# A change to a kernel

A Trainium2 kernel in raw Bass. Each change is traced through the code before it is run; then its result is given, and at the end why.

## The inputs

From the reference program:

~~~python
kernel_name = 'mk_flamingo_gated_d1_seqx_r2_0bf9e9'
~~~

The reference program's inputs, by name, type and shape:

~~~text
x: float32 [16, 256, 1024]
ctx_512: float32 [16, 256, 256]
g_xattn: float32 [1]
g_ffn: float32 [1]
L0_ffn_w_cls: float32 [64, 1024]
L0_ffn_bias: float32 [64]
L0_ffn_w_gate_up: float32 [32, 1024, 1024]
L0_ffn_w_down: float32 [32, 512, 1024]
~~~

## The kernel

This version passes the check below. Parts that the changes do not touch are left out, as marked.

~~~python
from contextlib import ExitStack
import concourse.bass as bass
from concourse import mybir
F32 = mybir.dt.float32
F16 = mybir.dt.float16
I32 = mybir.dt.int32
U32 = mybir.dt.uint32
ALU = mybir.AluOpType
ACT = mybir.ActivationFunctionType
AXX = mybir.AxisListType.X
P = 128
D = 32
G = 4
KV = 8
NH = G * KV
S = 256
T2 = S // P
H = NH * D
KB = H // P
NROUTED = 32
NALL = 64
TOPK = 8
CAP = 512
CT = CAP // P
FF = 512
FB = FF // P
ROUTE_SCALE = 1.5
LN_EPS = 1e-5
ROUTE_EPS = 1e-20
XS_SCALE = 64.0
C_SCALE = 16.0
W_SCALE = 256.0
A_SCALE = 32.0
M_SCALE = 32768.0
P_LOG = 12
NO_SLOT = float(1 << 20)
TR_P, TR_R = 12, 6
CHUNKS = FB + 2
WRING = 3
class Tally:
    def __init__(self, engine, sem, base=0):
        self.engine, self.sem, self.base, self.n = engine, sem, base, 0
    def add(self, instruction):
        instruction.then_inc(self.sem, 1)
        self.n += 1
        return self.base + self.n
    def wait(self, value=None):
        self.engine.wait_ge(self.sem, self.base + self.n if value is None else value)
    def close(self, steps):
        assert self.n == steps, (self.n, steps)
def gated_block_kernel(nc, x, ctx_512, g_xattn, g_ffn, w_cls, bias, w_gate_up, w_down, out, nb=16, ne=NROUTED):
    ntok = nb * S
    x_v = x.rearrange("b (t p) h -> b p t h", p=P)
    c_v = ctx_512.rearrange("b (t p) h -> b p t h", p=P)
# ... lines 55 to 58 left out
    pairs = nc.dram_tensor("pairs", [ntok, 2 * H], F16).ap()
    lists = nc.dram_tensor("lists", [NROUTED * CAP, 2], I32).ap()
    pairs_v = pairs.rearrange("(b t p) h -> b p t h", p=P, t=T2)
    lists_v = lists.rearrange("(e p c) w -> e p (c w)", p=P, c=CT)
    lists_all = lists.rearrange("(p a) w -> p (a w)", p=P)
    with ExitStack() as whole:
        stack = [whole]
        def sb(name, shape, dt=F32):
            return stack[-1].enter_context(nc.sbuf_tensor(name, shape, dt))
        def sem(name):
            return whole.enter_context(nc.semaphore(name))
        psum = whole.enter_context(nc.psum_tensor("psum", [P, 8, 512], F32))
        ident = sb("ident", [P, P], F16)
        wraw = sb("wraw", [P, WRING, 2048])
        wpair = sb("wpair", [P, WRING, 2, 2048], F16)
        first = ExitStack()
        stack.append(first)
        x1 = sb("x1", [P, T2, H])
        xr = sb("xr", [P, T2, H])
        xn = sb("xn", [P, T2, H])
        cx = sb("cx", [P, T2, KV, D])
        qd = sb("qd", [P, T2, NH, 3, D], F16)
        kd = sb("kd", [P, 2, T2, KV, 98], F16)
# ... lines 82 to 170 left out
        pool_order = sem("pool_order")
# ... lines 172 to 185 left out
        t_full, t_free = sem("t_full"), sem("t_free")
# ... lines 187 to 202 left out
        def fills_p(b):
            return 0 if isinstance(b, int) and b == 0 else (TR_P + TR_R) * (b - 1) + TR_P
        def fills_r(b):
            last = isinstance(b, int) and b == nb - 1
            return (TR_P + TR_R) * b + (TR_P if last else 2 * TR_P)
        def fill_q(b, kv):
            return fills_p(b) + 2 + kv + (1 if kv >= 6 else 0)
        def fill_m(b, hf):
            return fills_p(b) + (11 if hf else 8)
        def loops(eng, step):
            step(0, 0, False)
            with eng.Fori(0, (nb - 2) // 2) as i:
                step(2 * i + 1, 1, False)
                step(2 * i + 2, 0, False)
            step(nb - 1, 1, True)
        def loops2(eng, step):
            step(0, 0, False)
            with eng.Fori(0, (ne - 2) // 2) as i:
                step(2 * i + 1, 1, False)
                step(2 * i + 2, 0, False)
            step(ne - 1, 1, True)
        def is_first(b):
            return isinstance(b, int) and b == 0
        def apart(eng):
            spare = spares.setdefault(eng.engine, None) or eng.alloc_register("spare")
            if spares[eng.engine] is None:
                eng.reg_mov(spare, 0)
            spares[eng.engine] = spare
            eng.reg_add(spare, spare, 0)
        spares = {}
        block = whole.enter_context(nc.Block())
        @block.sync
        def _(sp):
            sp.dma_start(gates[:, 0:1], g_xattn.rearrange("(a b) -> a b", a=1).to_broadcast([P, 1])).then_inc(small_in, 16)
            sp.dma_start(gates[:, 1:2], g_ffn.rearrange("(a b) -> a b", a=1).to_broadcast([P, 1])).then_inc(small_in, 16)
            sp.dma_start(bias_b[:], bias.rearrange("(a b) -> a b", a=1).to_broadcast([P, NALL])).then_inc(small_in, 16)
            sp.dma_start(wcraw, w_cls).then_inc(small_in, 16)
            sp.dma_start(x1[:], x_v[0]).then_inc(x1_in, 16)
            sp.dma_start(cx[:], c_v[0].rearrange("p t (k d) -> p t k d", d=D)).then_inc(cx_in, 16)
            sp.wait_ge(consts, 1)
            sp.dma_start(lists_all, empty[:].rearrange("p a w -> p (a w)")).then_inc(lists_set, 16)
            def load_next(b):
                sp.wait_ge(qd_ready, b)
                sp.wait_ge(kd_ready, b)
                sp.dma_start(x1[:], x_v[b]).then_inc(x1_in, 16)
                sp.dma_start(cx[:], c_v[b].rearrange("p t (k d) -> p t k d", d=D)).then_inc(cx_in, 16)
            def maxima(b, par):
                for hf in range(2):
                    sp.wait_ge(x_free, fill_m(b, hf) + 1)
                    if not is_first(b) and not (isinstance(b, int) and b < 2):
                        sp.wait_ge(t_full, 16 * (b - 1))
                    hs = hf * NH // 2
                    for part in range(2):
                        sp.dma_start(qs[96 + part:97 + part, par, hs:hs + NH // 2, :],
                                     mrow[16 * part:16 * part + 16, hf, :]).then_inc(mrow_in[hf], 16)
            def store(b):
                sp.wait_ge(x2_ready, b + 1)
                sp.dma_start(o_v[b], x2[:]).then_inc(x2_out, 16)
                sp.wait_ge(xs_ready, b + 1)
                sp.dma_start(pairs_v[b], xs[:].rearrange("p t a h -> p t (a h)")).then_inc(pairs_out, 16)
            def step(b, par, last):
                if not is_first(b):
                    store(b - 1)
                    sp.wait_ge(x2_ready, b)
                sp.dma_start(xr[:], x_v[b]).then_inc(xr_in, 16)
                if not last:
                    if not (isinstance(b, int) and b == nb - 2):
                        pass
                    maxima(b + 1, 1 - par)
            load_next_limit = nb
            maxima(0, 0)
            def full_step(b, par, last):
                if not last and not (isinstance(b, int) and b >= load_next_limit - 1):
                    load_next(b + 1)
                step(b, par, last)
            loops(sp, full_step)
            store(nb - 1)
            def weights(e, i):
                r = i % WRING
                n = CHUNKS * e + i
                if not (isinstance(n, int) and n < WRING):
                    sp.wait_ge(wpair_lo, n - WRING + 1)
                if i < FB:
# ... lines 286 to 292 left out
            def get_slots(e, par):
                if not (isinstance(e, int) and e < 2):
                    sp.wait_ge(added, 16 * CT * (e - 1))
                sp.dma_start(slots[:, par].rearrange("p c w -> p (c w)"), lists_v[e]).then_inc(slots_in[par], 16)
            for i in range(WRING):
                weights(0, i)
            sp.wait_ge(lists_out, 16 * T2 * TOPK * nb)
            sp.wait_ge(stage1, 4)
            sp.wait_ge(x2_out, 16 * nb)
            sp.wait_ge(pairs_out, 16 * nb)
            get_slots(0, 0)
            def step2(e, par, last):
                if not last:
                    get_slots(e + 1, 1 - par)
                for i in range(WRING, CHUNKS):
                    weights(e, i)
                if not last:
                    for i in range(WRING):
                        weights(e + 1, i)
            loops2(sp, step2)
            sp.wait_ge(added, 16 * CT * ne)
        @block.gpsimd
        def _(pool):
            def const(ins):
                ins.then_inc(pool_order, 1)
                pool_n[0] += 1
                pool.wait_ge(pool_order, pool_n[0])
            pool_n = [0]
            const(pool.iota(empty[:], pattern=[[0, NROUTED * CT], [0, 2]], base=int(NO_SLOT), channel_multiplier=0))
            pool.memset(ident[:], 0.0).then_inc(consts, 1)
            pool.wait_ge(consts, 1)
            const(pool.affine_select(out=ident[:], in_=ident[:], compare_op=ALU.not_equal, fill=1.0, base=0,
                                     pattern=[[-1, P]], channel_multiplier=1))
            const(pool.memset(ones[:], 1.0))
            const(pool.affine_select(out=tri[:], in_=ones[:], compare_op=ALU.is_gt, fill=0.0, base=0,
                                     pattern=[[1, P]], channel_multiplier=-1))
            const(pool.iota(iota_e[:], pattern=[[1, NROUTED]], base=0, channel_multiplier=0,
                            allow_small_or_imprecise_dtypes=True))
            const(pool.iota(slot0[:], pattern=[[CAP, NROUTED]], base=-int(NO_SLOT), channel_multiplier=0,
                            allow_small_or_imprecise_dtypes=True))
            const(pool.iota(token[:], pattern=[[P, T2], [0, TOPK]], base=0, channel_multiplier=1,
                            allow_small_or_imprecise_dtypes=True))
            const(pool.memset(half[:], -0.5))
            const(pool.memset(pbias[:], P_LOG * 0.6931471805599453))
            const(pool.memset(carry[:], 0.0))
            const(pool.memset(kd[:], 1.0))
            const(pool.memset(ks[96:98, :, :, :], M_SCALE))
            pool.memset(half[:], -0.5).then_inc(consts, 1)
            pool.wait_ge(consts, 2)
            def power(which, n):
                pool.wait_ge(var_ready, n)
                pool.tensor_tensor(rstd[:, which], veps[:, which], half[:], ALU.pow).then_inc(rstd_ready, 1)
            def norm1(b):
                power(0, 1 if is_first(b) else 2 * b)
            def norm2(b, last=False):
                power(1, 2 * b + 3 - (1 if last else 0))
            def low_probs(b, kv):
                u = 16 * b + 2 * kv + 1
                pool.wait_ge(phi_ready, u + 1)
                if not (isinstance(u, int) and u < 4):
                    pool.wait_ge(v_full, 8 * b + kv - 1)
                r = (2 * kv + 1) % 4
                pool.tensor_tensor(plo[:, r], prob[:, 1], phi[:, r], ALU.subtract).then_inc(plo_pool, 1)
            def scatter(b, n0, n1):
                if n0 == 0:
                    pool.wait_ge(entry_ready, b + 1)
                    apart(pool)
                for n in range(n0, n1):
                    pool.indirect_dma_start(
                        out=lists, out_offset=bass.IndirectOffsetOnAxis(ap=dest[:, n:n + 1].bitcast(U32), axis=0),
                        in_=entry[:, n, :], in_offset=None, bounds_check=NROUTED * CAP - 1,
                        oob_is_err=False).then_inc(lists_out, 16)
            def step(b, par, last):
                if not is_first(b):
                    norm2(b - 1)
                if not last:
                    norm1(b + 1)
                for kv in range(KV):
                    low_probs(b, kv)
                    if not is_first(b) and kv >= 4:
                        scatter(b - 1, (kv - 4) * 4, (kv - 3) * 4)
            norm1(0)
            pool.wait_ge(lists_set, 16)
            loops(pool, step)
            norm2(nb - 1, True)
            scatter(nb - 1, 0, T2 * TOPK)
            pool.wait_ge(lists_out, 16 * T2 * TOPK * nb)
            pool.memset(slots[:], 0).then_inc(stage1, 1)
            pool.wait_ge(stage1, 4)
            pool.wait_ge(pairs_out, 16 * nb)
            pool.wait_ge(x2_out, 16 * nb)
            pool.memset(xg[:], 0.0).then_inc(pool_order, 1)
            pool.wait_ge(pool_order, pool_n[0] + 1)
            def gather(e, par):
                pool.wait_ge(slots_in[par], 8 * e + 16 if par == 0 else 8 * (e + 1))
                if not is_first(e):
                    pool.wait_ge(gt_full, 8 * e)
                apart(pool)
                for c in range(CT):
                    pool.indirect_dma_start(
                        out=xg[:, c].rearrange("p a h -> p (a h)"), out_offset=None, in_=pairs,
                        in_offset=bass.IndirectOffsetOnAxis(ap=slots[:, par, c, 0:1].bitcast(U32), axis=0),
                        bounds_check=ntok - 1, oob_is_err=False).then_inc(gathered, 16)
            def add(e, par):
                if not is_first(e):
                    pool.wait_ge(added, 16 * CT * e)
                for c in range(CT):
                    pool.wait_ge(y_free, 8 * e + 5 + c)
                    apart(pool)
                    pool.indirect_dma_start(
                        out=o_rows, out_offset=bass.IndirectOffsetOnAxis(ap=slots[:, par, c, 0:1].bitcast(U32), axis=0),
                        in_=ys[:, c, :], in_offset=None, bounds_check=ntok - 1, oob_is_err=False,
                        compute_op=ALU.add).then_inc(added, 16)
            def step2(e, par, last):
                if not last:
                    gather(e + 1, 1 - par)
                add(e, par)
            gather(0, 0)
            loops2(pool, step2)
            pool.wait_ge(added, 16 * CT * ne)
        @block.scalar
        def _(act):
            act.wait_ge(small_in, 64)
            act.activation(tgate[:], gates[:], ACT.Tanh).then_inc(setup_act, 1)
            act.activation(wcpair[:, 0, :], wcraw, ACT.Copy, scale=W_SCALE).then_inc(setup_act, 1)
            act.wait_ge(consts, 2)
            def hi_q(b):
                act.wait_ge(nmr_ready, 1 if is_first(b) else 2 * b)
                if not is_first(b):
                    act.wait_ge(x_full, fill_q(b - 1, KV - 1) + 1)
                for t in range(T2):
                    for c in range(2):
                        act.activation(qd[:, t, :, c, :], x1[:, t].rearrange("p (h d) -> p h d", d=D), ACT.Identity,
                                       scale=rstd[:, 0, t:t + 1], bias=nmr[:, 0, t:t + 1]).then_inc(qhi_ready, 1)
            def hi_k(b, par):
                act.wait_ge(cx_in, 16 * (b + 1))
                if not (isinstance(b, int) and b < 2):
                    act.wait_ge(v_full, 8 * (b - 1))
                for c in (0, 2):
                    act.activation(kd[:, par, :, :, c * D:(c + 1) * D], cx[:], ACT.Copy, scale=C_SCALE).then_inc(khi_ready, 1)
            def hi_x(b, last=False):
                act.wait_ge(nmr_ready, 2 * b + 3 - (1 if last else 0))
                if not is_first(b):
                    act.wait_ge(x_full, fills_r(b - 1) + 4)
                    act.wait_ge(pairs_out, 16 * b)
                for t in range(T2):
                    act.activation(xs[:, t, 0, :], x2[:, t], ACT.Identity, scale=rstd[:, 1, t:t + 1],
                                   bias=nmr[:, 1, t:t + 1]).then_inc(xhi_ready, 1)
            def k_stack(b, par):
                for u in range(2):
                    act.wait_ge(x_full, fills_p(b) + u + 1)
                    act.activation(ks[0:96, par, 4 * u:4 * u + 4, :].rearrange("p k s -> p (k s)"), ps_x16[0:96, :],
                                   ACT.Copy).then_inc(x_free, 1)
            def q_stack(b, par, kv):
                act.wait_ge(x_full, fill_q(b, kv) + 1)
                if kv == 0 and not (isinstance(b, int) and b < 2):
                    act.wait_ge(t_full, 16 * (b - 1))
                act.activation(qs[0:96, par, G * kv:G * kv + G, :].rearrange("p k s -> p (k s)"), ps_x16[0:96, :],
                               ACT.Copy).then_inc(x_free, 1)
            def m_rows(b, hf):
                act.wait_ge(x_full, fill_m(b, hf) + 1)
                if not is_first(b):
                    act.wait_ge(mrow_in[hf], 32 * b)
                act.activation(mrow[:, hf, :], ps_x16[0:32, 0:S], ACT.Copy).then_inc(x_free, 1)
            def x_stack(b):
                for u in range(4):
                    t, part = u // 2, u % 2
                    act.wait_ge(x_full, fills_r(b) + u + 1)
                    act.activation(xt[:, part, t].rearrange("p k s -> p (k s)"), ps_x16[:, :],
                                   ACT.Copy).then_inc(x_free, 1)
            def router_exp(b):
                act.wait_ge(lneg_ready, b + 1)
                for t in range(T2):
                    act.activation(lexp[:, t], lg[:, t], ACT.Exp, bias=lneg[:, t:t + 1],
                                   scale=1.0 / (XS_SCALE * W_SCALE)).then_inc(lexp_ready, 1)
            def exps(b, kv):
                for tt in range(2):
                    u = 2 * kv + tt
                    n = 16 * b + u
                    act.wait_ge(t_full, n + 1)
                    if not (isinstance(n, int) and n < 2):
                        act.wait_ge(plo_dve if tt == 0 else plo_pool, 8 * b + kv)
                    act.activation(prob[:, tt], ps_t[:, u % 2], ACT.Exp, bias=pbias[:],
                                   scale=1.0 / (XS_SCALE * C_SCALE * float(D) ** 0.5)).then_inc(t_free, 1)
# ... lines 477 to 483 left out
            def step(b, par, last):
                for kv in range(KV):
                    exps(b, kv)
                    if kv == 0 and not is_first(b):
                        hi_x(b - 1)
                    if kv == 1 and not last:
                        hi_q(b + 1)
                        hi_k(b + 1, 1 - par)
                    if kv == 1 and not is_first(b):
                        x_stack(b - 1)
                    if kv == 2 and not is_first(b):
                        router_exp(b - 1)
                    if kv == 4 and not last:
                        k_stack(b + 1, 1 - par)
                    if kv == 7 and not last:
                        m_rows(b + 1, 0)
                    if kv >= 4 and not last:
                        q_stack(b + 1, 1 - par, 2 * kv - 8)
                        q_stack(b + 1, 1 - par, 2 * kv - 7)
                if not last:
                    m_rows(b + 1, 1)
# ... lines 505 to 515 left out
            router_exp(nb - 1)
            act.wait_ge(lexp_ready, 2 * nb)
            act.activation(tgate[:, 0:1], pbias[:], ACT.Copy).then_inc(stage1, 1)
            act.wait_ge(stage1, 4)
            def split_hi(e, i):
                n = CHUNKS * e + i
                r = i % WRING
                act.wait_ge(w_in[r], 32 * (2 * e + i // WRING + 1))
                if i >= WRING:
                    act.wait_ge(gu_full, 2 * (FB * e + i - WRING + 1))
                elif not is_first(e):
                    if i == 0:
                        act.wait_ge(gu_full, 2 * FB * e)
                    else:
                        act.wait_ge(y_full, 8 * e - 8 + 4 * i)
                act.activation(wpair[:, r, 0], wraw[:, r], ACT.Copy, scale=W_SCALE).then_inc(wpair_hi, 1)
            def silu(e, j):
                n = FB * e + j
                act.wait_ge(gu_full, 2 * n + 1)
                if not (isinstance(n, int) and n < 2):
                    act.wait_ge(a32_ready, n - 1)
                act.activation(sg[:, j % 2], ps_gu[:, j % 2, 0], ACT.Silu, scale=1.0 / (XS_SCALE * W_SCALE)).then_inc(sg_ready, 1)
            def act_hi(e, j):
                n = FB * e + j
                act.wait_ge(a32_ready, n + 1)
                if not is_first(e) and j == 0:
                    act.wait_ge(y_full, 8 * e)
                act.activation(apair[:, 0, j], a32[:, j % 2], ACT.Copy).then_inc(ahi_ready, 1)
            def y_out(e, par, m):
                n, c = m // CT, m % CT
                act.wait_ge(y_full, 8 * e + m + 1)
                if not is_first(e) and n == 0 and c == 0:
                    act.wait_ge(added, 16 * CT * e)
                act.activation(ys[:, c, n * 512:(n + 1) * 512], ps_y[:, m % 2], ACT.Copy,
                               scale=slots[:, par, c, 1:2].bitcast(F32)).then_inc(y_free, 1)
            def step2(e, par, last):
                act.wait_ge(slots_in[par], 8 * e + 16 if par == 0 else 8 * (e + 1))
                for j in range(FB):
                    if j + 2 < CHUNKS:
                        split_hi(e, j + 2)
                    silu(e, j)
                    act_hi(e, j)
                for m in range(8):
                    if m == 0 and not last:
                        split_hi(e + 1, 0)
                    if m == 4 and not last:
                        split_hi(e + 1, 1)
                    y_out(e, par, m)
# ... lines 564 to 567 left out
        def _(dve):
            setup = Tally(dve, dve_order)
            def link(ins, tally):
                tally.add(ins)
                tally.wait()
            dve.wait_ge(setup_act, 2)
            dve.tensor_scalar(tg_at[:], tgate[:, 0:1], 1.0 / C_SCALE, None, ALU.mult).then_inc(setup_dve, 1)
            dve.tensor_scalar(tg_ff[:], tgate[:, 1:2], ROUTE_SCALE / (A_SCALE * W_SCALE), None, ALU.mult).then_inc(setup_dve, 1)
            dve.scalar_tensor_tensor(out=wcpair[:, 1, :], in0=wcraw, scalar=W_SCALE, in1=wcpair[:, 0, :],
                                     op0=ALU.mult, op1=ALU.subtract).then_inc(setup_dve, 1)
            for u in range(2):
                dve.wait_ge(wc_t, u + 1)
                dve.tensor_copy(wc[:, :, u, :], ps_x16[:, 0:KB * NALL].rearrange("p (k e) -> p k e", k=KB)).then_inc(setup_dve, 1)
            dve.wait_ge(consts, 2)
            dve.wait_ge(setup_dve, 5)
            def norm_stats(src, which, tally):
                for t in range(T2):
                    for c in range(2):
                        tally.add(dve.bn_stats(stats[:, which, t, c], src[:, t, 512 * c:512 * c + 512]))
                tally.wait()
                apart(dve)
                for t in range(T2):
                    tally.add(dve.bn_aggr(mv[:, which, t], stats[:, which, t]))
                tally.wait()
                scale = XS_SCALE ** -2
                dve.tensor_scalar(veps[:, which], mv[:, which, :, 1], scale, LN_EPS * scale, ALU.mult, ALU.add).then_inc(var_ready, 1)
            def norm_apply(src, which, n, tally):
                dve.wait_ge(rstd_ready, n)
                dve.scalar_tensor_tensor(out=nmr[:, which], in0=mv[:, which, :, 0], scalar=-1.0, in1=rstd[:, which],
                                         op0=ALU.mult, op1=ALU.mult).then_inc(nmr_ready, 1)
                dve.wait_ge(nmr_ready, n)
                for t in range(T2):
                    tally.add(dve.tensor_scalar(xn[:, t], src[:, t], rstd[:, which, t:t + 1], nmr[:, which, t:t + 1],
                                                ALU.mult, ALU.add))
                tally.wait()
            def stats_q(b, tally):
                dve.wait_ge(x1_in, 16 * (b + 1))
                norm_stats(x1, 0, tally)
            def low_q(b, tally):
                norm_apply(x1, 0, 1 if is_first(b) else 2 * b, tally)
                if not is_first(b):
                    dve.wait_ge(x_full, fill_q(b - 1, KV - 1) + 1)
                for t in range(T2):
                    dve.wait_ge(qhi_ready, 4 * b + 2 * t + 2)
                    ins = dve.tensor_tensor(qd[:, t, :, 2, :], xn[:, t].rearrange("p (h d) -> p h d", d=D),
                                            qd[:, t, :, 0, :], ALU.subtract)
                    if t == 0:
                        tally.add(ins)
                ins.then_inc(qd_ready, 1)
            def low_k(b, par):
                dve.wait_ge(khi_ready, 2 * b + 2)
                dve.scalar_tensor_tensor(out=kd[:, par, :, :, D:2 * D].rearrange("p t k d -> p (t k) d"),
                                         in0=cx[:].rearrange("p t k d -> p (t k) d"), scalar=C_SCALE,
                                         in1=kd[:, par, :, :, 0:D].rearrange("p t k d -> p (t k) d"),
                                         op0=ALU.mult, op1=ALU.subtract).then_inc(kd_ready, 1)
            def maxima(b, kv):
                for t in range(T2):
                    for pr in range(2):
                        n = 32 * b + 4 * kv + 2 * t + pr
                        dve.wait_ge(s_full, n + 1)
                        if kv == 0 and t == 0 and pr == 0 and not is_first(b):
                            dve.wait_ge(mpair_ready, 2 * b)
                        h = G * kv + 2 * pr
                        dve.tensor_reduce(mx[:, t, h:h + 2], ps_s[:, pr].rearrange("p (h s) -> p h s", h=2),
                                          AXX, ALU.max).then_inc(s_free, 1)
            def max_pairs(b, hf, tally):
                dve.wait_ge(s_free, 32 * b + 16 * (hf + 1))
                if not is_first(b):
                    dve.wait_ge(x_full, fill_m(b - 1, hf) + 1)
                src = mx[:, :, hf * 16:hf * 16 + 16]
                link(dve.tensor_scalar(mpair[:, hf, :, 0, :], src, -1.0 / M_SCALE, None, ALU.mult), tally)
                dve.scalar_tensor_tensor(out=mpair[:, hf, :, 1, :], in0=src, scalar=-1.0 / M_SCALE,
                                         in1=mpair[:, hf, :, 0, :], op0=ALU.mult, op1=ALU.subtract).then_inc(mpair_ready, 1)
            def low_probs(b, kv):
                u = 16 * b + 2 * kv
                dve.wait_ge(phi_ready, u + 1)
                if not (isinstance(u, int) and u < 4):
                    dve.wait_ge(v_full, 8 * b + kv - 1)
                r = (2 * kv) % 4
                dve.tensor_tensor(plo[:, r], prob[:, 0], phi[:, r], ALU.subtract).then_inc(plo_dve, 1)
            def heads_out(b, kv, tally):
                dve.wait_ge(v_full, 8 * b + kv + 1)
                link(dve.reciprocal(recip[:], ps_v[:, :, :, D]), tally)
                dve.tensor_tensor(at[:, :, G * kv:G * kv + G, :], ps_v[:, :, :, 0:D],
                                  recip[:].unsqueeze(3).to_broadcast([P, T2, G, D]), ALU.mult).then_inc(v_free, 1)
            def residual(b, tally, last=False):
                dve.wait_ge(xr_in, 16 * (b + 1))
                dve.wait_ge(v_free, 8 * (b + 1))
                if not is_first(b):
                    dve.wait_ge(x2_out, 16 * b)
                    dve.wait_ge(xs_ready, b)
                dve.scalar_tensor_tensor(out=x2[:].rearrange("p t h -> p (t h)"), in0=at[:].rearrange("p t h d -> p (t h d)"),
                                         scalar=tg_at[:], in1=xr[:].rearrange("p t h -> p (t h)"),
                                         op0=ALU.mult, op1=ALU.add).then_inc(x2_ready, 1)
                dve.wait_ge(x2_ready, b + 1)
                norm_stats(x2, 1, tally)
            def low_x(b, tally, last=False):
                norm_apply(x2, 1, 2 * b + 3 - (1 if last else 0), tally)
                for t in range(T2):
                    dve.wait_ge(xhi_ready, 2 * b + t + 1)
                    ins = dve.tensor_tensor(xs[:, t, 1], xn[:, t], xs[:, t, 0], ALU.subtract)
                    if t == 0:
                        tally.add(ins)
                ins.then_inc(xs_ready, 1)
            def bc(ap, shape):
                return ap.to_broadcast(shape)
            def router_a(b, tally):
                dve.wait_ge(x_full, fills_r(b) + 5)
                dve.tensor_reduce(lg[:], ps_x[:, 0:2 * T2 * NALL].rearrange("p (t a e) -> p t e a", t=T2, a=2),
                                  AXX, ALU.add).then_inc(x_free, 1)
                dve.wait_ge(x_free, fills_r(b) + 5)
                link(dve.tensor_reduce(lmax[:], lg[:], AXX, ALU.max), tally)
                dve.tensor_scalar(lneg[:], lmax[:], -1.0 / (XS_SCALE * W_SCALE), None, ALU.mult).then_inc(lneg_ready, 1)
            def router_b(b, tally):
                dve.wait_ge(lexp_ready, 2 * b + 2)
                link(dve.tensor_reduce(lsum[:], lexp[:], AXX, ALU.add), tally)
                link(dve.reciprocal(lrec[:], lsum[:]), tally)
                link(dve.tensor_tensor(score[:], lexp[:], bc(lrec[:].unsqueeze(2), [P, T2, NALL]), ALU.mult), tally)
                link(dve.tensor_tensor(biased[:], score[:], bc(bias_b[:].unsqueeze(1), [P, T2, NALL]), ALU.add), tally)
                apart(dve)
                for t in range(T2):
                    tally.add(dve.max(top[:, t], biased[:, t]))
                tally.wait()
                apart(dve)
                for t in range(T2):
                    tally.add(dve.max_index(topi[:, t], top[:, t], biased[:, t]))
                    tally.add(dve.match_replace(left[:, t], top[:, t], biased[:, t], -1e30))
                tally.wait()
                dve.tensor_tensor(mask[:], left[:], biased[:], ALU.not_equal).then_inc(mask_ready, 1)
                tally.add(dve.tensor_copy(topf[:], topi[:]))
                dve.wait_ge(mask_ready, b + 1)
                link(dve.tensor_tensor(wsel[:], score[:], mask[:], ALU.mult), tally)
                tally.add(dve.tensor_reduce(wsum[:, :, 0], wsel[:], AXX, ALU.add))
                tally.add(dve.tensor_reduce(wzero[:, :, 0], wsel[:, :, NROUTED:], AXX, ALU.add))
# ... lines 702 to 705 left out
                tally.wait()
                link(dve.tensor_scalar(wsum[:], wsum[:], ROUTE_EPS, None, ALU.add), tally)
                link(dve.reciprocal(wrec[:], wsum[:]), tally)
                link(dve.tensor_tensor(wzero[:], wzero[:], wrec[:], ALU.mult), tally)
                link(dve.tensor_scalar(wzero[:], wzero[:], ROUTE_SCALE, 1.0, ALU.mult, ALU.add), tally)
                link(dve.scalar_tensor_tensor(out=wfac[:, :, 0], in0=wzero[:, :, 0], scalar=tg_ff[:], in1=wrec[:, :, 0],
                                              op0=ALU.mult, op1=ALU.mult), tally)
                link(dve.tensor_tensor(coef[:], wsel[:, :, 0:NROUTED], bc(wfac[:], [P, T2, NROUTED]), ALU.mult), tally)
            def router_c(b, tally):
                dve.wait_ge(x_full, fills_r(b) + 6)
# ... lines 716 to 719 left out
                link(dve.scalar_tensor_tensor(out=place[:], in0=pos[:], scalar=float(CAP), in1=place[:],
                                              op0=ALU.is_lt, op1=ALU.mult), tally)
                for w, src in ((0, place), (1, coef)):
                    for t in range(T2):
                        tally.add(dve.tensor_tensor(pick[:, w, t], hot[:, t], bc(src[:, t].unsqueeze(1), [P, TOPK, NROUTED]), ALU.mult))
                tally.wait()
                link(dve.tensor_reduce(picked[:], pick[:].rearrange("p w t k e -> p w (t k) e"), AXX, ALU.add), tally)
                if not is_first(b):
                    dve.wait_ge(lists_out, 16 * T2 * TOPK * b)
                tally.add(dve.tensor_scalar(dest[:], picked[:, 0], NO_SLOT, None, ALU.add))
                tally.add(dve.tensor_copy(entry[:, :, 1].bitcast(F32), picked[:, 1]))
                link(dve.tensor_copy(entry[:, :, 0], token[:].rearrange("p t k -> p (t k)")), tally)
                dve.tensor_scalar(token[:], token[:], float(S), None, ALU.add).then_inc(entry_ready, 1)
                dve.wait_ge(entry_ready, b + 1)
            N_RES, N_LOWX, N_RA, N_RB, N_RC = 6, 3, 1, 21, 11
            N_R = N_RES + N_LOWX + N_RA + N_RB + N_RC
            N_P = 6 + 3 + 2
            N_V = KV
            def orders(b):
                if is_first(b):
                    return N_P
                return N_P + (N_P + N_V) + (N_P + N_V + N_R) * (b - 1)
            def step(b, par, last):
                tally = Tally(dve, dve_order, orders(b))
                for kv in range(KV):
                    if kv == 0 and not is_first(b):
                        residual(b - 1, tally)
                    low_probs(b, kv)
                    if kv == 0 and not is_first(b):
                        low_x(b - 1, tally)
                    if kv == 0 and not last:
                        stats_q(b + 1, tally)
                    if kv == 1 and not last:
                        low_q(b + 1, tally)
                        low_k(b + 1, 1 - par)
                    if kv > 0:
                        heads_out(b, kv - 1, tally)
                    if kv == 2 and not is_first(b):
                        router_a(b - 1, tally)
                    if kv == 3 and not is_first(b):
                        router_b(b - 1, tally)
                    if kv == 4 and not is_first(b):
                        router_c(b - 1, tally)
                    if kv >= 4 and not last:
                        maxima(b + 1, 2 * kv - 8)
                        maxima(b + 1, 2 * kv - 7)
                    if kv == 6 and not last:
                        max_pairs(b + 1, 0, tally)
                if not last:
                    max_pairs(b + 1, 1, tally)
                heads_out(b, KV - 1, tally)
                tally.close((0 if last else N_P) + N_V + (0 if is_first(b) else N_R))
            tally = Tally(dve, dve_order, 0)
            stats_q(0, tally)
# ... lines 774 to 790 left out
            def split_lo(e, i):
                n = CHUNKS * e + i
                r = i % WRING
                dve.wait_ge(wpair_hi, n + 1)
                dve.scalar_tensor_tensor(out=wpair[:, r, 1], in0=wraw[:, r], scalar=W_SCALE, in1=wpair[:, r, 0],
                                         op0=ALU.mult, op1=ALU.subtract).then_inc(wpair_lo, 1)
            def take_t(e, par, u):
                c, part = u // 2, u % 2
                dve.wait_ge(gt_full, 8 * e + u + 1)
                dve.tensor_copy(xgt[:, par, part, :, c * P:(c + 1) * P],
                                ps_g16[u % 2].rearrange("p (k t) -> p k t", k=KB)).then_inc(gt_free, 1)
            def gate_up(e, j):
                n = FB * e + j
                dve.wait_ge(gu_full, 2 * n + 2)
                dve.wait_ge(sg_ready, n + 1)
                if not (isinstance(n, int) and n < 2):
                    dve.wait_ge(alo_ready, n - 1)
                dve.scalar_tensor_tensor(out=a32[:, j % 2], in0=ps_gu[:, j % 2, 1],
                                         scalar=A_SCALE / (XS_SCALE * W_SCALE), in1=sg[:, j % 2],
                                         op0=ALU.mult, op1=ALU.mult).then_inc(a32_ready, 1)
            def act_lo(e, j):
                n = FB * e + j
                dve.wait_ge(ahi_ready, n + 1)
                dve.tensor_tensor(apair[:, 1, j], a32[:, j % 2], apair[:, 0, j], ALU.subtract).then_inc(alo_ready, 1)
            def step2(e, par, last):
                for j in range(FB):
                    if j + 2 < CHUNKS:
                        split_lo(e, j + 2)
                    gate_up(e, j)
                    act_lo(e, j)
                if not last:
                    for u in range(8):
                        take_t(e + 1, 1 - par, u)
                    split_lo(e + 1, 0)
                    split_lo(e + 1, 1)
# ... lines 826 to 831 left out
        def _(pe):
# ... lines 833 to 842 left out
            def take_bank(n):
                if not (isinstance(n, int) and n == 0):
                    pe.wait_ge(x_free, n)
            def k_transpose(b, par):
                pe.wait_ge(kd_ready, b + 1)
                for u in range(2):
                    take_bank(fills_p(b) + u)
                    for k in range(4):
                        for t in range(T2):
                            mm = pe.transpose(ps_x16[0:96, k * S + t * P:k * S + (t + 1) * P], kd[:, par, t, 4 * u + k, 0:96], ident[:])
                    mm.then_inc(x_full, 1)
            def q_transpose(b, kv):
                if kv == 0:
                    pe.wait_ge(qd_ready, b + 1)
                take_bank(fill_q(b, kv))
                for g in range(G):
                    for t in range(T2):
                        mm = pe.transpose(ps_x16[0:96, g * S + t * P:g * S + (t + 1) * P],
                                          qd[:, t, G * kv + g].rearrange("p c d -> p (c d)"), ident[:])
                mm.then_inc(x_full, 1)
            def m_transpose(b, hf):
                pe.wait_ge(mpair_ready, 2 * b + hf + 1)
                take_bank(fill_m(b, hf))
                for t in range(T2):
                    mm = pe.transpose(ps_x16[0:32, t * P:(t + 1) * P], mpair[:, hf, t].rearrange("p a h -> p (a h)"), ident[:])
                mm.then_inc(x_full, 1)
# ... lines 869 to 881 left out
            def scores_t(b, par, kv):
                if kv % 4 == 0:
                    pe.wait_ge(mrow_in[kv // 4], 32 * (b + 1))
                for tt in range(2):
                    n = 16 * b + 2 * kv + tt
                    if not (isinstance(n, int) and n < 2):
                        pe.wait_ge(t_free, n - 1)
                    for pr in range(2):
                        h = G * kv + 2 * pr
                        mm = pe.matmul(ps_t[:, tt, 512 * pr:512 * pr + 512], ks[0:98, par, kv, tt * P:(tt + 1) * P],
                                       qs[0:98, par, h:h + 2, :], start=True, stop=True)
                    mm.then_inc(t_full, 1)
            def values(b, par, kv):
                pe.wait_ge(plo_dve, 8 * b + kv + 1)
# ... lines 896 to 911 left out
            def x_transpose(b, us):
                for u in us:
                    t, part = u // 2, u % 2
                    if u == 0:
                        pe.wait_ge(xs_ready, b + 1)
                    take_bank(fills_r(b) + u)
                    for k in range(KB):
                        mm = pe.transpose(ps_x16[:, k * P:(k + 1) * P], xs[:, t, part, k * P:(k + 1) * P], ident[:])
                    mm.then_inc(x_full, 1)
            def logits(b):
                take_bank(fills_r(b) + 4)
                for t in range(T2):
                    for part in range(2):
                        for k in range(KB):
                            mm = pe.matmul(ps_x[:, t * 2 * NALL:(t + 1) * 2 * NALL], xt[:, part, t, k, :],
                                           wc[:, k].rearrange("p a e -> p (a e)"), start=(part == 0 and k == 0),
                                           stop=(part == 1 and k == KB - 1))
                mm.then_inc(x_full, 1)
            def counts(b):
                pe.wait_ge(mask_ready, b + 1)
                take_bank(fills_r(b) + 5)
                m0, m1 = mask[:, 0, 0:NROUTED], mask[:, 1, 0:NROUTED]
                n = NROUTED
                pe.matmul(ps_x[:, 0:n], tri[:], m0, start=True, stop=True)
                pe.matmul(ps_x[:, n:2 * n], ones[:], m0, start=True, stop=False)
                pe.matmul(ps_x[:, n:2 * n], tri[:], m1, start=False, stop=True)
                pe.matmul(ps_x[:, 2 * n:3 * n], ones[:], m0, start=True, stop=False)
                pe.matmul(ps_x[:, 2 * n:3 * n], ones[:], m1, start=False, stop=True).then_inc(x_full, 1)
            def step(b, par, last):
                for kv in range(KV):
                    scores_t(b, par, kv)
                    if kv == 1 and not is_first(b):
                        x_transpose(b - 1, range(4))
                    if kv == 2 and not is_first(b):
                        logits(b - 1)
                    if kv > 0:
                        values(b, par, kv - 1)
                    if kv == 4 and not is_first(b):
                        counts(b - 1)
                    if kv == 4 and not last:
                        k_transpose(b + 1, 1 - par)
                    if kv >= 4 and not last:
                        if kv == 7:
                            m_transpose(b + 1, 0)
                        q_transpose(b + 1, 2 * kv - 8)
                        scores(b + 1, 1 - par, 2 * kv - 8)
                        q_transpose(b + 1, 2 * kv - 7)
                        scores(b + 1, 1 - par, 2 * kv - 7)
                values(b, par, KV - 1)
                if not last:
                    m_transpose(b + 1, 1)
# ... lines 963 to 972 left out
            counts(nb - 1)
            pe.wait_ge(x_free, fills_r(nb - 1) + 6)
            pe.transpose(ps_x16[0:32, 0:P], ident[:, 0:32], ident[:]).then_inc(stage1, 1)
            pe.wait_ge(stage1, 4)
            def t_rows(e, us):
                for u in us:
                    c, part = u // 2, u % 2
                    if u == 0:
                        pe.wait_ge(gathered, 16 * CT * (e + 1))
                    n = 8 * e + u
                    if not (isinstance(n, int) and n < 2):
                        pe.wait_ge(gt_free, n - 1)
                    for k in range(KB):
                        mm = pe.transpose(ps_g16[u % 2][:, k * P:(k + 1) * P], xg[:, c, part, k * P:(k + 1) * P], ident[:])
                    mm.then_inc(gt_full, 1)
            TERMS = ((0, 0), (0, 1), (1, 0))
            def up(e, par, j):
                n = FB * e + j
                pe.wait_ge(wpair_lo, CHUNKS * e + j + 1)
                if not (isinstance(n, int) and n < 2):
                    pe.wait_ge(a32_ready, n - 1)
                w = wpair[:, j % WRING].rearrange("p a (k h f) -> p a k h f", k=KB, h=2)
                for h in range(2):
                    for k in range(KB):
                        for a, c in TERMS:
                            mm = pe.matmul(ps_gu[:, j % 2, h], w[:, a, k, h, :], xgt[:, par, c, k, :],
                                           start=(k == 0 and (a, c) == (0, 0)), stop=(k == KB - 1 and a == 1))
                    mm.then_inc(gu_full, 1)
# ... lines 1001 to 1015 left out
            def step2(e, par, last):
                for j in range(FB):
                    up(e, par, j)
                if not last:
                    t_rows(e + 1, range(8))
                for n2 in range(2):
                    down(e, n2)
# ... lines 1023 to 1025 left out
_INS = ['x', 'ctx_512', 'g_xattn', 'g_ffn', 'L0_ffn_w_cls', 'L0_ffn_bias', 'L0_ffn_w_gate_up', 'L0_ffn_w_down']
_OUTS = [((16, 256, 1024), 'float32')]
def kernel(**inputs):
# ... lines 1029 to 1034 left out
    for name in _INS:
        a = _np.ascontiguousarray(inputs[name])
        arrays[f"in_{name}_dram"] = a
        args.append(nc.dram_tensor(f"in_{name}_dram", a.shape, _mybir.dt.from_np(a.dtype), kind="ExternalInput").ap())
    for i, (shape, dtype) in enumerate(_OUTS):
        dt = _mybir.dt.from_np(_np.dtype(dtype))
        args.append(nc.dram_tensor(f"out_{i}_dram", shape, dt, kind="ExternalOutput").ap())
# ... lines 1042 to 1045 left out
~~~

## The check

Each version is built for the chip and then run in the instruction-level simulator with its race detector on. The run must end, and the outputs must be finite and agree with the reference within bounds. A version can fail by a data race, a semaphore race, a deadlock, NaN or inf, wrong values, a read of memory that it has not written, or a refusal by the build. The simulator fills memory that was never written with NaN and refuses most reads of bytes that still belong to an earlier tile. The race detector takes semaphore waits and drains, with what follows from them, as order. Queue order serves between TensorE's matmuls and transposes, except in the row-tile case below; on another engine it does not order a compute instruction's write after an earlier compute instruction's read, whatever the distance. It also counts as data races, when nothing orders them, two engines on one PSUM bank and 32-partition quadrant, reads included; two matmuls from different row tiles of one tiling mode into one bank and quadrant; and two Pool instructions in which different Q7 cores both read or both write the same 16 partitions, the cores being counted from each operand's start partition. A wait on an engine's compute instruction covers its earlier compute instructions. Most reads of SBUF or PSUM bytes last written under another tensor's name are refused, padding included.

## Change 1, to the kernel above

~~~diff
--- before.py
+++ after.py
@@ -69,6 +69,7 @@
             return whole.enter_context(nc.semaphore(name))
         psum = whole.enter_context(nc.psum_tensor("psum", [P, 8, 512], F32))
         ident = sb("ident", [P, P], F16)
+        spare = sb("spare", [P, 4])
         wraw = sb("wraw", [P, WRING, 2048])
         wpair = sb("wpair", [P, WRING, 2, 2048], F16)
         first = ExitStack()
@@ -223,13 +224,6 @@
             step(ne - 1, 1, True)
         def is_first(b):
             return isinstance(b, int) and b == 0
-        def apart(eng):
-            spare = spares.setdefault(eng.engine, None) or eng.alloc_register("spare")
-            if spares[eng.engine] is None:
-                eng.reg_mov(spare, 0)
-            spares[eng.engine] = spare
-            eng.reg_add(spare, spare, 0)
-        spares = {}
         block = whole.enter_context(nc.Block())
         @block.sync
         def _(sp):
@@ -249,8 +243,6 @@
             def maxima(b, par):
                 for hf in range(2):
                     sp.wait_ge(x_free, fill_m(b, hf) + 1)
-                    if not is_first(b) and not (isinstance(b, int) and b < 2):
-                        sp.wait_ge(t_full, 16 * (b - 1))
                     hs = hf * NH // 2
                     for part in range(2):
                         sp.dma_start(qs[96 + part:97 + part, par, hs:hs + NH // 2, :],
@@ -333,12 +325,17 @@
             const(pool.iota(token[:], pattern=[[P, T2], [0, TOPK]], base=0, channel_multiplier=1,
                             allow_small_or_imprecise_dtypes=True))
             const(pool.memset(half[:], -0.5))
+            const(pool.memset(spare[:, 3:4], 0.0))
             const(pool.memset(pbias[:], P_LOG * 0.6931471805599453))
             const(pool.memset(carry[:], 0.0))
             const(pool.memset(kd[:], 1.0))
             const(pool.memset(ks[96:98, :, :, :], M_SCALE))
             pool.memset(half[:], -0.5).then_inc(consts, 1)
             pool.wait_ge(consts, 2)
+            n0 = pool_n[0]
+            def carry_wait(n):
+                pool.wait_ge(pool_order, n0 + n)
+                pool.tensor_tensor(spare[:, 2:3], spare[:, 3:4], spare[:, 3:4], ALU.mult).then_inc(pool_order, 1)
             def power(which, n):
                 pool.wait_ge(var_ready, n)
                 pool.tensor_tensor(rstd[:, which], veps[:, which], half[:], ALU.pow).then_inc(rstd_ready, 1)
@@ -356,7 +353,7 @@
             def scatter(b, n0, n1):
                 if n0 == 0:
                     pool.wait_ge(entry_ready, b + 1)
-                    apart(pool)
+                    carry_wait(b)
                 for n in range(n0, n1):
                     pool.indirect_dma_start(
                         out=lists, out_offset=bass.IndirectOffsetOnAxis(ap=dest[:, n:n + 1].bitcast(U32), axis=0),
@@ -382,23 +379,24 @@
             pool.wait_ge(pairs_out, 16 * nb)
             pool.wait_ge(x2_out, 16 * nb)
             pool.memset(xg[:], 0.0).then_inc(pool_order, 1)
-            pool.wait_ge(pool_order, pool_n[0] + 1)
+            n0 += nb + 1
+            pool.wait_ge(pool_order, n0)
             def gather(e, par):
                 pool.wait_ge(slots_in[par], 8 * e + 16 if par == 0 else 8 * (e + 1))
                 if not is_first(e):
                     pool.wait_ge(gt_full, 8 * e)
-                apart(pool)
+                carry_wait(0 if is_first(e) else (CT + 1) * (e - 1) + 1)
                 for c in range(CT):
                     pool.indirect_dma_start(
                         out=xg[:, c].rearrange("p a h -> p (a h)"), out_offset=None, in_=pairs,
                         in_offset=bass.IndirectOffsetOnAxis(ap=slots[:, par, c, 0:1].bitcast(U32), axis=0),
                         bounds_check=ntok - 1, oob_is_err=False).then_inc(gathered, 16)
-            def add(e, par):
+            def add(e, par, last):
                 if not is_first(e):
                     pool.wait_ge(added, 16 * CT * e)
                 for c in range(CT):
                     pool.wait_ge(y_free, 8 * e + 5 + c)
-                    apart(pool)
+                    carry_wait((CT + 1) * e + c + (2 if not last else 1))
                     pool.indirect_dma_start(
                         out=o_rows, out_offset=bass.IndirectOffsetOnAxis(ap=slots[:, par, c, 0:1].bitcast(U32), axis=0),
                         in_=ys[:, c, :], in_offset=None, bounds_check=ntok - 1, oob_is_err=False,
@@ -406,7 +404,7 @@
             def step2(e, par, last):
                 if not last:
                     gather(e + 1, 1 - par)
-                add(e, par)
+                add(e, par, last)
             gather(0, 0)
             loops2(pool, step2)
             pool.wait_ge(added, 16 * CT * ne)
@@ -580,12 +578,14 @@
                 dve.tensor_copy(wc[:, :, u, :], ps_x16[:, 0:KB * NALL].rearrange("p (k e) -> p k e", k=KB)).then_inc(setup_dve, 1)
             dve.wait_ge(consts, 2)
             dve.wait_ge(setup_dve, 5)
+            def carry_wait(tally):
+                tally.add(dve.memset(spare[:, 0:1], 0.0))
             def norm_stats(src, which, tally):
                 for t in range(T2):
                     for c in range(2):
                         tally.add(dve.bn_stats(stats[:, which, t, c], src[:, t, 512 * c:512 * c + 512]))
                 tally.wait()
-                apart(dve)
+                carry_wait(tally)
                 for t in range(T2):
                     tally.add(dve.bn_aggr(mv[:, which, t], stats[:, which, t]))
                 tally.wait()
@@ -684,11 +684,11 @@
                 link(dve.reciprocal(lrec[:], lsum[:]), tally)
                 link(dve.tensor_tensor(score[:], lexp[:], bc(lrec[:].unsqueeze(2), [P, T2, NALL]), ALU.mult), tally)
                 link(dve.tensor_tensor(biased[:], score[:], bc(bias_b[:].unsqueeze(1), [P, T2, NALL]), ALU.add), tally)
-                apart(dve)
+                carry_wait(tally)
                 for t in range(T2):
                     tally.add(dve.max(top[:, t], biased[:, t]))
                 tally.wait()
-                apart(dve)
+                carry_wait(tally)
                 for t in range(T2):
                     tally.add(dve.max_index(topi[:, t], top[:, t], biased[:, t]))
                     tally.add(dve.match_replace(left[:, t], top[:, t], biased[:, t], -1e30))
@@ -731,9 +731,9 @@
                 link(dve.tensor_copy(entry[:, :, 0], token[:].rearrange("p t k -> p (t k)")), tally)
                 dve.tensor_scalar(token[:], token[:], float(S), None, ALU.add).then_inc(entry_ready, 1)
                 dve.wait_ge(entry_ready, b + 1)
-            N_RES, N_LOWX, N_RA, N_RB, N_RC = 6, 3, 1, 21, 11
+            N_RES, N_LOWX, N_RA, N_RB, N_RC = 7, 3, 1, 23, 11
             N_R = N_RES + N_LOWX + N_RA + N_RB + N_RC
-            N_P = 6 + 3 + 2
+            N_P = 7 + 3 + 2
             N_V = KV
             def orders(b):
                 if is_first(b):
~~~

### Trace

1. The hunks in the diff's order:
- `spare = sb("spare", [P, 4])` adds 16 bytes per partition on the `whole` stack.
- `apart` and `spares`, a register add that touched no memory or semaphore, are removed.
- In `sync`'s `maxima`, the `t_full` wait before the DMA into `qs[96:98, par]` goes.
- Pool gains a constant memset of `spare[:, 3:4]`, plus `n0` and a `carry_wait(n)` that waits on and increments `pool_order`.
- `scatter`, `gather` and `add` call it with computed numbers. `n0 += nb + 1` follows the `xg` memset, and `add` takes `last`.
- DVE gains a `carry_wait(tally)` memset of `spare[:, 0:1]`: one in `norm_stats`, two in `router_b`.
- `N_RES` goes 6 to 7, `N_RB` 21 to 23, `N_P` 11 to 12.

2. The new buffer. It is 16 bytes, entered between `ident` (256 bytes) and `wraw`, so later tensors shift a little and keep 4-byte alignment. The total cannot be formed because lines 82 to 170 are left out, and the growth is small. `spare` stays on `whole`, so it does not share bytes with the second phase. Columns 0, 2 and 3 are used: DVE writes 0, Pool writes 2 and reads 3. These bytes are disjoint.

3. Can the removed `t_full` wait expose `qs`? The DMA for block b overwrites rows 96 and 97 of parity b mod 2. `scores_t(b-2, ...)` reads them through `qs[0:98, par, h:h + 2, :]`. The wait that remains is `sp.wait_ge(x_free, fill_m(b, hf) + 1)`.
- For b=2, hf=0: `fills_p(2)` = 18+12 = 30, `fill_m` = 38, and the wait is for 39.
- Fill 38 is evacuated by ACT's `m_rows(2, 0)`, which waits `x_full` >= 39.
- PE raises `x_full` to 39 in `m_transpose(2, 0)`, issued in `step(1)` at kv=7, after `scores_t(1, 1, 7)` and so after every `scores_t(0, 0, kv)`.

4. Can `x_free` reach 39 another way, since both ACT and DVE increment it? `take_bank(n)` makes PE wait for `x_free` >= n before fill n, and each fill is evacuated once. With 38 evacuations behind it, the 39th must be fill 38's. The order within a block agrees: k fills 0 and 1, q0 to q5 at 2 to 7, m0 at 8, q6 and q7 at 9 and 10, m1 at 11. PE's increment sits on an engine instruction. The Trainium skill's TensorE page says matmuls start and complete in program order, so it covers the older score matmuls.

5. A middle trip, b=7: `fill_m(7, 0)` = 18*6+12+8 = 128. PE issues it in step 6 at kv=7, after all of block 5's `scores_t`. The last trip, b=15, comes from step 14, after block 13. For hf=1 the transpose comes later still. Blocks 0 and 1 have no earlier reader of their parity. `scores` is partly left out, but block b-2's calls lie in step b-3, also earlier on PE.

6. What of the earlier DMA into the same rows (WAW)? `scores_t(b-2)` waits `mrow_in[kv // 4]` for 32*(b-1), the full count of both parts for that half. Step 3's chain carries that completion to sync. `q_stack` writes rows 0:96 only and keeps its own `t_full` wait. The removed wait was implied by the chain of `x_free`, ACT and `x_full`.

7. Pool setup. `const(pool.memset(spare[:, 3:4], 0.0))` increments and waits before any `carry_wait`, so column 3 is written under this name before it is read. `n0 = pool_n[0]` is taken after the last `const`, and the `consts` memsets do not count. The `tensor_tensor` is SBUF only, fp32, all from partition 0, and 0*0 is finite. Each Q7 core reads and writes its own 16 partitions.

8. Does `scatter`'s parameter `n0` disturb `carry_wait`? `carry_wait` closes over the outer `n0`; the parameter is local to `scatter`. An int plus a loop expression already occurs in `orders`.

9. The `scatter` counts, relative to the first `n0`. `carry_wait(b)` runs only when the parameter `n0` is 0, once per block. Block 0 waits +0 and leaves +1. Block 7 waits +7 and leaves +8. Block 15, called after the loops, waits +15 and leaves +16. Each wait needs exactly the previous increment, which also orders the WAW on `spare[:, 2:3]`. The `xg` memset makes +17, and `n0 += nb + 1` adds 17, so the wait needs all of them.

10. The second phase, relative to the new `n0`, with CT=4.
- `gather(0)` waits 0 and leaves 1.
- Step 0: `gather(1)` waits 5*0+1=1 and leaves 2. `add(0)` waits 2, 3, 4, 5 and leaves 6.
- Step 1: `gather(2)` waits 6 and leaves 7. `add(1)` waits 7 to 10 and leaves 11.
- Step 15: `gather(16)` waits 76. `add(15)` waits 77 to 80 and leaves 81.
- Step 31 is last, with no gather. The count stands at 5*31+1 = 156, and `add(31)` waits 156+c.

Every value is met by the immediately preceding increment, so there is neither deadlock nor ambiguity. Only Pool increments this semaphore in the printed lines.

11. Could the DMA after the new Pool instruction escape the `y_free`, `slots_in` or `entry_ready` waits? Those stand before `carry_wait` on the same in-order stream, and later entries issue after them. The GPSIMD page warns that Pool program order is no barrier between cores, but no DMA reads `spare`, and the operands it does read come from DVE, ACT or DMAs already waited for.

12. The DVE memsets. In `norm_stats` the memset follows `tally.wait()`, so the previous memset of column 0 has completed. In `router_b` the first follows `link(... biased ...)`, which waits, and the second follows `tally.wait()` after `dve.max`. The `bn_stats` to `bn_aggr`, `biased` to `max`, and `top` to `max_index` dependences are still waited before use. The memset is an engine instruction that shares no bytes with its neighbours.

13. Tally constants.
- `norm_stats`: 4+1+2 = 7, which is `N_RES`.
- `N_P`: 7 for `stats_q`, 3 for `low_q`, 2 links in `max_pairs`, giving 12.
- `router_b`: the printed lines give 4+2+4+1+1+2+6 = 20. The old 21 implies one in left-out lines 702 to 705, and two new memsets give 23.
- `N_R` = 7+3+1+23+11 = 45.

Bases: `orders(0)`=12; step 0 adds 12+8, and `orders(1)`=32. Step 1 adds 12+8+45=65, and `orders(2)`=97. The last step closes with 8+45. Lines 774 to 790, with the DVE prologue and tail, are left out, so their use of these constants cannot be checked.

14. Weighing: no printed line yields a fault. The riskiest change is the DMA into `qs[96:98, par]` without `t_full`, closed by `sp.wait_ge(x_free, fill_m(b, hf) + 1)` through `act.wait_ge(x_full, fill_m(b, hf) + 1)`. The new counters agree on first, middle and last trips. The remaining risk lies in left-out lines and SBUF space. The forecast is that the version passes.

Verdict before the run: it passes the check (chance of passing: 90 in 100).

### Result

The version passed the check.

## Why change 1 passed

A near version deadlocked:

~~~text
DeadlockException: Deadlock detected!
simulate(): machine quiescent with 20 timeline(s) still parked — deadlock:
  core 0 I-1951: parked on SemWait { wait: SyncWait { sync_type: semaphore, id: 160, ant_name: Some("y_full"), wait_mode: sem_ge_imm, wait_value: Some(1), wait_reg: None }, receive_overhead_ns: 8 }
  core 0 I-3781: parked on SemWait { wait: SyncWait { sync_type: semaphore, id: 153, ant_name: Some("gt_full"), wait_mode: sem_ge_imm, wait_value: Some(9), wait_reg: None }, receive_overhead_ns: 7 }
[cut]
~~~

From that version to this one:

~~~diff
--- before.py
+++ after.py
@@ -386,5 +386,5 @@
                 if not is_first(e):
                     pool.wait_ge(gt_full, 8 * e)
-                carry_wait((CT + 1) * e)
+                carry_wait(0 if is_first(e) else (CT + 1) * (e - 1) + 1)
                 for c in range(CT):
                     pool.indirect_dma_start(
~~~

The place most easily broken is the arithmetic of Pool's `pool_order` ring. Each `carry_wait(n)` waits for `n0 + n` and then adds one, so its number may not exceed the increments already made.

In the second phase, relative to the new `n0`, `gather(0, 0)` waits 0 and leaves 1. `gather(1, ...)` must therefore wait 1, and `carry_wait(0 if is_first(e) else (CT + 1) * (e - 1) + 1)` gives 5*0+1 = 1. Later gathers run before `add(e - 1)` and meet 6, 11 and so on.

The near version had `carry_wait((CT + 1) * e)`. For e = 1 it waits 5 while the count is 1, and only Pool, parked there, could raise it in the printed lines. The DMAs of `gather(1, ...)` never issue, so PE would stop at `pe.wait_ge(gathered, 16 * CT * (e + 1))`, which is 128, in `t_rows(1, ...)`, called before `down(0, ...)`.

The message fits. `gt_full` >= 9 is `take_t(1, ...)` at u = 0 (8+0+1). `y_full` >= 1 is likely `y_out(0, ...)` at m = 0. The message as cut does not show the Pool wait, but this line is the only one that differs.

The deciding rule comes from the code: a wait on a semaphore that only the waiting engine increments must not exceed the increments already issued before it.

The trace in hindsight. Step 10 decided it: it ran `gather(1)` at 1, `gather(2)` at 6, `gather(16)` at 76 and the last adds from 156, and each recounts correctly. Step 14 ranked the `qs[96:98, par]` DMA as riskiest, while the near run broke at the `gather` count; steps 3 to 5 close the DMA through `x_free` (39 at block 2; fill 128, so a wait for 129, at block 7). Steps 2 and 13 left doubts on omitted lines: the SBUF total, one unseen `router_b` tally entry (20 printed against 21), and the DVE prologue and tail. The pass settles these for the simulator. `scores`, partly omitted, was placed only by its calls. Chip behaviour is not run.

To carry over. When an engine waits on a semaphore that only it increments, replay its calls in issued order for the first, second and last trips, including a prefetch call made before the current trip's own work, and compare each wait with the count so far.
